# A change to a kernel

A Trainium2 kernel in raw Bass. Each change is traced through the code before it is run; then its result is given, and at the end why.

## The inputs

The reference program's inputs, by name, type and shape:

~~~text
x: float32 [2, 256, 128]
ctx_1024: float32 [2, 512, 128]
mask_1x1xSxS2_ik0: int32 [1, 1, 256, 512]
L0_attn_in_proj_weight: float32 [384, 128]
L0_attn_in_proj_bias: float32 [384]
L0_attn_rel_pos_keys: float32 [33, 128]
L0_attn_out_w: float32 [128, 128]
L0_attn_out_b: float32 [128]
L0_xattn_wq: float32 [128, 128]
L0_xattn_bq: float32 [128]
L0_xattn_wk: float32 [128, 128]
L0_xattn_bk: float32 [128]
L0_xattn_wv: float32 [128, 128]
L0_xattn_bv: float32 [128]
L0_xattn_wo: float32 [128, 128]
L0_xattn_bo: float32 [128]
L0_ffn_gate_w: float32 [128, 8]
L0_ffn_gate_b: float32 [8]
L0_ffn_w1: float32 [8, 128, 512]
L0_ffn_b1: float32 [8, 512]
L0_ffn_w2: float32 [8, 512, 128]
L0_ffn_b2: float32 [8, 128]
L0_ffn_ws1: float32 [128, 512]
L0_ffn_bs1: float32 [512]
L0_ffn_ws2: float32 [512, 128]
L0_ffn_bs2: float32 [128]
~~~

## The kernel

This version passes the check below. Parts that the changes do not touch are left out, as marked.

~~~python
from contextlib import ExitStack
import concourse.bass as bass
from concourse import mybir
F32 = mybir.dt.float32
F32R = mybir.dt.float32r
BF16 = mybir.dt.bfloat16
I32 = mybir.dt.int32
U32 = mybir.dt.uint32
ALU = mybir.AluOpType
ACT = mybir.ActivationFunctionType
AX = mybir.AxisListType
P = 128
B = 2
S = 256
SK = 512
H = 16
D = P // H
NT = B * S // P
QT = S // P
KT = SK // P
E = 8
EX = E + 1
HID = 512
HC = HID // P
GH = 4
NG = H // GH
QROWS = 32
KROWS = 2 + 3 * D
VROWS = 16
STEPS = B * NG
LN_EPS = 1e-5
HEAD_SCALE = float(D) ** -0.5
NEG = -1e9
# ... lines 34 to 39 stand in the diff
_at = 0
for _name, _n in (("in_b", 3 * P), ("rel", 3 * D), ("out_b", P), ("bq", P), ("bv", P), ("bo", P),
                  ("gate_b", E), ("iota", E), ("e", 4), ("minus_half", 4)):
    ROW[_name] = (_at, _at + _n)
    _at += _n
ROW_N = _at
COL = {}
_at = 0
for _name, _n in (("ident", P), ("out_w", P), ("wq", P), ("wo", P), ("gate_w", E), ("b1", EX * HC), ("bk", 1)):
# ... lines 49 to 55 stand in the diff
        def sem(name):
            return ctx.enter_context(nc.semaphore(name))
        def views(region, *shapes):
            out, at = [], 0
            for shape in shapes:
                n = 1
                for k in shape:
                    n *= k
                v = region[:, at:at + n]
                names = "abcd"[:len(shape)]
                if len(shape) > 1:
                    v = v.rearrange(f"p ({' '.join(names)}) -> p {' '.join(names)}", **dict(zip(names, shape)))
                out.append(v)
                at += n
            assert at <= region.shape[1]
            return out
        region_p = sb("region_p", [P, 2 * GH * KT * S])
        region_m = sb("region_m", [P, QT * SK + B * PROJ_W])
        region_n = sb("region_n", [P, QT * SK])
        region_x = sb("region_x", [P, B * S + PROJ_W])
        region_j = sb("region_j", [P, 4 * SK // 2])
# ... lines 77 to 86 left out
        b2r = sb("b2r", [EX, P])
        msk, bias_qkkv = views(region_m, (QT, SK), (B, PROJ_W))
        msk = msk.bitcast(I32)
        w1s = sb("w1s", [P, EX, HID])
        w2s = sb("w2s", [P, EX, HC, P])
# ... lines 92 to 95 left out
        ident = cl("ident")
# ... lines 97 to 106 left out
        res = sb("res", [P, NT, P])
        stats = sb("stats", [P, NT, 6])
        mv = sb("mv", [P, NT, 2])
        vare = sb("vare", [P, NT])
        rstd = sb("rstd", [P, NT])
# ... lines 112 to 123 left out
        kx = sb("kx", [P, NG, GH, B * SK], F32R)
        vx = sb("vx", [P, B * KT, H, VROWS])
        qf = sb("qf", [P, NT, P])
        qx = sb("qx", [P, NT, H, QROWS])
        qx_t = sb("qx_t", [P, NG, NT * P], F32R)
        qm_t = sb("qm_t", [P, 2, S], F32R)
# ... lines 130 to 135 left out
        x2, x2_t = views(region_n, (NT, P), (B, S))
        logit = sb("logit", [P, NT, E])
        top = sb("top", [P, NT, 8])
        topi = sb("topi", [P, NT, 8], U32)
        topf = sb("topf", [P, NT, 2])
        gap = sb("gap", [P, NT])
        e2 = sb("e2", [P, NT])
        den = sb("den", [P, NT])
# ... lines 144 to 155 stand in the diff
        in_x, in_mask, in_w1, in_w2, in_b2 = sem("in_x"), sem("in_mask"), sem("in_w1"), sem("in_w2"), sem("in_b2")
        ones_ready, in_ones, heads_done, kx_rows, out_done = sem("ones_ready"), sem("in_ones"), sem("heads_done"), sem("kx_rows"), sem("out_done")
# ... lines 158 to 165 stand in the diff
        kt_ready, kt_taken = sem("kt_ready"), sem("kt_taken")
        v_ready, v_taken = sem("v_ready"), sem("v_taken")
        kx_zero_v, kx_zero_g, kx_zero_a, vx_pad = sem("kx_zero_v"), sem("kx_zero_g"), sem("kx_zero_a"), sem("vx_pad")
        kl_ready, identb_ready = sem("kl_ready"), sem("identb_ready")
        mbias_ready, mt_ready, mt_taken = sem("mbias_ready"), sem("mt_ready"), sem("mt_taken")
        qx_ready, qxt_ready, qxt_taken = sem("qx_ready"), sem("qxt_ready"), sem("qxt_taken")
        turn_full, turn_free = sem("turn_full"), sem("turn_free")
        s_ready, max_done, negmax_ready = sem("s_ready"), sem("max_done"), sem("negmax_ready")
        st_ready, exp_done = sem("st_ready"), sem("exp_done")
        pv_ready, pv_taken, pv_zero = sem("pv_ready"), sem("pv_taken"), sem("pv_zero")
        x2_ready, comb_ready = sem("x2_ready"), sem("comb_ready")
        gap_ready, e2_ready = sem("gap_ready"), sem("e2_ready")
        up_ready, gelu_done, down_done, acc_done = sem("up_ready"), sem("gelu_done"), sem("down_done"), sem("acc_done")
        fin_ready = sem("fin_ready")
        warm_ready = sem("warm_ready")
        v_chain, g_chain = sem("v_chain"), sem("g_chain")
        inside = {(0, 2): "att_t1", (1, 0): "out_w1", (1, 3): "x1_t1", (2, 0): "q1", (2, 2): "qt2", (2, 3): "qt3",
                  (3, 0): "o0", (6, 0): "att2_t0", (6, 1): "wo0", (7, 0): "x2_t0", (7, 1): "gate0", (7, 3): "o6"}
        for i in range(3, STEPS):
            inside[i, 2] = f"o{i - 2}"
        turns = ["att_t0", "out_w0", "x1_t0", "q0", "qm0"]
        for i in range(STEPS):
# ... lines 188 to 199 stand in the diff
        @block.sync
        def _(sp):
            sp.dma_start(xw[:, :], x_t_w).then_inc(in_xw, 16)
            sp.dma_start(cw[:, :], ctx_w).then_inc(in_cw, 16)
            sp.dma_start(col[:, :], cols).then_inc(in_col, 16)
            sp.dma_start(xtok[:, :, :], x_tok).then_inc(in_x, 16)
            sp.dma_start(msk[:, :, :], mask).then_inc(in_mask, 16)
            sp.wait_ge(ones_ready, 1)
            sp.wait_ge(kx_zero_v, 1)
            sp.wait_ge(kx_zero_a, 1)
            sp.wait_ge(kx_zero_g, 1)
            for g in range(GH):
                sp.dma_start(kx[32 * g:32 * g + 2, :, g, :].bitcast(F32),
                             ones[0:2, :].unsqueeze(1).broadcast_to([2, NG, B * SK])).then_inc(in_ones, 16)
            parts = heads.rearrange("h d j n -> (h d) j n")
            sp.wait_ge(kt_taken, 4)
            for j in (0, 2):
                sp.dma_start(parts[:, j, :], kh_[:, :]).then_inc(heads_done, 16)
            sp.wait_ge(kl_ready, 1)
            sp.dma_start(parts[:, 1, :], kl_[:, :]).then_inc(heads_done, 16)
            sp.wait_ge(heads_done, 16 * 3)
            for g in range(GH):
                sp.dma_start(kx[32 * g + 2:32 * g + KROWS, :, g, :].bitcast(F32),
                             heads.rearrange("(a g) d j n -> g (d j) a n", g=GH)[g]).then_inc(kx_rows, 16)
            sp.dma_start(w1s[:, :, :], w1).then_inc(in_w1, 16)
# ... lines 225 to 230 stand in the diff
            sp.wait_ge(out_done, 16 * B)
        @block.gpsimd
        def _(pool):
            pool.memset(ones[0:2, :], 1.0).then_inc(ones_ready, 1)
            pool.memset(kx[:, 2:4, :, :].bitcast(F32), 0.0).then_inc(kx_zero_g, 1)
            pool.wait_ge(in_row, 16)
            pool.wait_ge(in_x, 16)
            pool.tensor_tensor(xb[:, :, :], xtok[:, :, :], rw("out_b").unsqueeze(1).broadcast_to([P, NT, P]),
                               ALU.add).then_inc(xb_ready, 1)
# ... lines 240 to 242 left out
            pool.tensor_tensor(kl[:, :], kf[:, :], kh[:, :].bitcast(F32), ALU.subtract).then_inc(kl_ready, 1)
            pool.memset(qx[:, :, :, 0:2], 0.0).then_inc(qx_pad, 1)
            pool.memset(qx[:, :, :, 2 + 3 * D:QROWS], 0.0).then_inc(qx_pad, 1)
            pool.memset(vx[:, :, :, D:D + 1], 1.0).then_inc(vx_pad, 1)
            pool.memset(vx[:, :, :, D + 1:VROWS], 0.0).then_inc(vx_pad, 1)
            pool.memset(comb[:, :, E:EX], 1.0).then_inc(vx_pad, 1)
            def inv_sqrt(k, t0):
                pool.wait_ge(var_ready, k)
                pool.tensor_tensor(rstd[:, t0:t0 + 2], vare[:, t0:t0 + 2], rw("minus_half")[:, 0:2], ALU.pow)\
                    .then_inc(rstd_ready, 1)
            def router_exp(b):
# ... lines 254 to 277 stand in the diff
            act.dma_start(row[:, :], rows).then_inc(in_row, 16)
            act.wait_ge(kx_zero_v, 1)
            act.activation(kx[:, 1, :, :], kx[:, 0, :, :].bitcast(F32), ACT.Copy).then_inc(kx_zero_a, 1)
            act.wait_ge(in_col, 16)
            for b in range(B):
                act.wait_ge(kt_ready, b + 1)
                act.activation(kf[:, b * SK:(b + 1) * SK], bank[4 + b][:, :], ACT.Identity, bias=cl("bk"))\
                    .then_inc(kt_taken, 1)
                act.activation(kh[:, b * SK:(b + 1) * SK], bank[4 + b][:, :], ACT.Identity, bias=cl("bk"))\
                    .then_inc(kt_taken, 1)
            def self_exp(t):
                act.wait_ge(sd_ready, t + 1)
                act.activation(se[:, t, :, :], sd[:, t, :, :], ACT.Exp, scale=HEAD_SCALE).then_inc(se_ready, 1)
# ... lines 291 to 300 stand in the diff
                act.wait_ge(pv_ready, i + 1)
                act.activation(ot[:, i % 2, :], bank[6][:, 0:S], ACT.Copy).then_inc(pv_taken, 1)
            self_exp(0)
            take("att_t0", att_t[:, 0:S], turn[:, 0:S])
            for half in range(2):
                act.wait_ge(mt_ready, half + 1)
                act.activation(mbias_t[:, 2 * half:2 * half + 2, :].rearrange("p k q -> p (k q)"),
                               bank[1 + 2 * half][:, :], ACT.Copy).then_inc(mt_taken, 1)
# ... lines 309 to 315 left out
            for i in range(STEPS):
                for g in range(GH):
                    n = GH * i + g
                    act.wait_ge(st_ready, n + 1)
                    if i >= 2:
                        act.wait_ge(pv_ready, i - 1)
# ... lines 322 to 328 left out
                    if what == "att_t1":
                        take(what, att_t[:, S:2 * S], turn[:, 0:S])
                    if what == "x1_t1":
                        take(what, x1_t[:, S:2 * S], turn[:, 0:S])
                    if what in ("qt2", "qt3"):
                        pair = int(what[2]) - 2
                        take(what, qx_t[:, 2 * pair:2 * pair + 2, S:2 * S],
                             turn[:, :].rearrange("p (a q) -> p a q", a=2))
                    if what == "att2_t0":
# ... lines 338 to 369 stand in the diff
                if turn_no[what]:
                    pe.wait_ge(turn_free, turn_no[what])
            pe.wait_ge(warm_ready, 1)
            for k in range(WARM):
                pe.matmul(turn[:, 0:P], ident_b[:, :], ident_b[:, :], start=True, stop=True)
# ... lines 375 to 385 left out
            for b in range(B):
                if b == 1:
                    pe.wait_ge(qkv_taken, 1)
                for k in range(KT):
                    mm = pe.matmul(bank[6 * (1 - b)][:, k * P:(k + 1) * P],
# ... lines 391 to 393 left out
            def masks_t():
                pe.wait_ge(mbias_ready, QT)
                pe.wait_ge(qkv_taken, NT)
                for half in range(2):
                    for k in range(2):
                        for q in range(QT):
                            kt = 2 * half + k
                            mm = pe.transpose(bank[1 + 2 * half][:, (k * QT + q) * P:(k * QT + q + 1) * P],
                                              mbias[:, q, kt * P:(kt + 1) * P], ident)
                    mm.then_inc(mt_ready, 1)
            def turn_tiles(what, src, b):
                turn_begin(what)
                for q in range(QT):
                    mm = pe.transpose(turn[:, q * P:(q + 1) * P], src[:, 2 * b + q, :], ident)
                mm.then_inc(turn_full, 1)
            def turn_product(what, lhs, rhs, n):
                turn_begin(what)
                for q in range(QT):
                    mm = pe.matmul(turn[:, q * P:q * P + n], lhs[:, q * P:(q + 1) * P], rhs, start=True, stop=True)
                mm.then_inc(turn_full, 1)
            def parts_t(dst, b, pair, done):
                for a2 in range(2):
                    for q in range(QT):
                        a = 2 * pair + a2
                        mm = pe.transpose(dst[:, (a2 * QT + q) * P:(a2 * QT + q + 1) * P],
                                          qx[:, 2 * b + q, GH * a:GH * a + GH, :], ident)
                mm.then_inc(done, 1)
            def issue(what):
                b = int(what[-1])
                if what.startswith("att_t"):
                    pe.wait_ge(att_ready, b + 1)
                    turn_tiles(what, att, b)
                elif what.startswith("out_w"):
                    pe.wait_ge(turn_free, full(f"att_t{b}"))
                    turn_product(what, att_t[:, b * S:(b + 1) * S], cl("out_w"), P)
                elif what.startswith("x1_t"):
                    pe.wait_ge(x1_ready, b + 1)
                    turn_tiles(what, x1, b)
                elif what.startswith("qt"):
                    pe.wait_ge(qx_ready, 2)
                    turn_begin(what)
                    parts_t(turn, 1, b - 2, turn_full)
                elif what.startswith("q"):
                    pe.wait_ge(turn_free, full(f"x1_t{b}"))
                    turn_product(what, x1_t[:, b * S:(b + 1) * S], cl("wq"), P)
                elif what.startswith("o"):
                    turn_out(b)
                elif what.startswith("att2_t"):
                    pe.wait_ge(turn_free, full(f"o{NG * (b + 1) - 1}"))
                    turn_tiles(what, att2, b)
                elif what.startswith("wo"):
                    pe.wait_ge(turn_free, full(f"att2_t{b}"))
                    turn_product(what, att2_t[:, :], cl("wo"), P)
                elif what.startswith("x2_t"):
                    pe.wait_ge(x2_ready, b + 1)
                    turn_tiles(what, x2, b)
                elif what.startswith("gate"):
                    pe.wait_ge(turn_free, full(f"x2_t{b}"))
                    turn_product(what, x2_t[:, b, :], cl("gate_w"), E)
# ... lines 453 to 479 left out
            def turn_negmax(i):
# ... lines 481 to 483 left out
                for q in range(QT):
                    mm = pe.transpose(turn[:, q * P:(q + 1) * P], qx[:, 2 * b + q, GH * a:GH * a + GH, :], ident)
                mm.then_inc(turn_full, 1)
            def scores_t(i, g):
# ... lines 488 to 493 left out
                for j in range(2):
# ... lines 495 to 497 left out
                    for k in range(2):
                        at = b * SK + (2 * j + k) * P
                        mm = pe.matmul(bank[pair + j][:, k * S:(k + 1) * S], kx[:, a, g, at:at + P],
                                       qm_t[:, i % 2, :], start=False, stop=(k == 1), skip_group_check=True)
                mm.then_inc(st_ready, 1)
            def values(i):
                b, a = i // NG, i % NG
                pe.wait_ge(exp_done, 2 * GH * (i + 1))
                if i == 0:
                    pe.wait_ge(v_taken, 2)
                    pe.wait_ge(vx_pad, 3)
                    pe.wait_ge(pv_zero, 1)
                if i >= 1:
                    pe.wait_ge(pv_taken, i)
                for k in range(KT):
                    for g in range(GH):
                        mm = pe.matmul(bank[6][32 * g:32 * g + VROWS, 0:S], vx[:, b * KT + k, GH * a + g, :],
                                       pt[:, (GH * i + g) % (2 * GH), k * S:(k + 1) * S],
                                       start=(k == 0), stop=(k == KT - 1))
                mm.then_inc(pv_ready, 1)
            def turn_out(i):
                pe.wait_ge(pv_taken, i + 1)
                turn_begin(f"o{i}")
                for q in range(QT):
                    mm = pe.transpose(turn[:, q * P:(q + 1) * P], ot[:, i % 2, q * P:(q + 1) * P], ident)
# ... lines 523 to 534 left out
            for i in range(STEPS):
                for g in range(GH):
                    if i + 1 < STEPS:
                        if i + 1 == NG and g == 0:
                            pe.wait_ge(turn_free, full("qt3"))
                        scores(i + 1, g)
                    scores_t(i, g)
                    if (i, g) in inside:
                        issue(inside[i, g])
                    if (i, g) == (STEPS - 1, 1):
                        values(i - 1)
                if 1 <= i < STEPS - 1:
                    values(i - 1)
# ... lines 548 to 575 stand in the diff
                turn_begin(f"comb_t{b}")
                for q in range(QT):
                    mm = pe.transpose(turn[0:EX, q * P:(q + 1) * P], comb[:, 2 * b + q, :], ident)
# ... lines 579 to 613 stand in the diff
            def link(ins):
                chain[0] += 1
                ins.then_inc(v_chain, 1)
                dve.wait_ge(v_chain, chain[0])
            def note(ins):
                chain[0] += 1
                ins.then_inc(v_chain, 1)
                return chain[0]
            dve.memset(ident_b[:, :], 0.0).then_inc(warm_ready, 1)
            dve.memset(kx[:, 0, :, :].bitcast(F32), 0.0).then_inc(kx_zero_v, 1)
            dve.wait_ge(in_row, 16)
            in_b, rel = rw("in_b"), rw("rel").rearrange("p (r d) -> p r d", r=3)
            for s in range(B):
                dve.tensor_copy(bias_qkkv[:, s, 0:P], in_b[:, 0:P]).then_inc(v_chain, 1)
                dve.tensor_copy(bias_qkkv[:, s, 3 * P:4 * P], in_b[:, 2 * P:3 * P]).then_inc(v_chain, 1)
# ... lines 629 to 663 left out
            def self_values(t):
# ... lines 665 to 672 left out
                dve.tensor_tensor(att[:, 2 * t:2 * t + 2, :].rearrange("p q n -> p (q n)"),
                                  prod[:, t, 0, :], prod[:, t, 1, :], ALU.add).then_inc(att_ready, 1)
# ... lines 675 to 680 left out
            dve.tensor_scalar(qsc[:, :], any_[:, :], HEAD_SCALE, None, ALU.mult).then_inc(v_chain, 1)
            dve.tensor_scalar(big[:, :], any_[:, :], NEG, None, ALU.mult).then_inc(v_chain, 1)
            chain[0] += 2
            dve.wait_ge(v_chain, chain[0])
            for q in range(QT):
                dve.tensor_scalar(mbias[:, q, :], gone[:, q, :], big[:, q:q + 1], None, ALU.mult)\
                    .then_inc(mbias_ready, 1)
            def context_values(b):
                dve.wait_ge(v_ready, b + 1)
                dve.tensor_tensor(vx[:, b * KT:(b + 1) * KT, :, 0:D],
# ... lines 691 to 699 stand in the diff
                    dve.bn_aggr(mv[:, 2 * b + q, :], stats[:, 2 * b + q, :]).then_inc(v_chain, 1)
                chain[0] += 2
# ... lines 702 to 712 stand in the diff
                        chain[0] += 1
                ins.then_inc(done, 1)
            def residual(b):
                dve.wait_ge(turn_full, full(f"out_w{b}"))
                dve.wait_ge(xb_ready, 1)
                dve.tensor_tensor(res[:, 2 * b:2 * b + 2, :], turn[:, 0:S].rearrange("p (q n) -> p q n", q=QT),
                                  xb[:, 2 * b:2 * b + 2, :], ALU.add).then_inc(turn_free, 1)
            def split_q(b):
                dve.wait_ge(turn_full, full(f"q{b}"))
                for q in range(QT):
                    ins = dve.scalar_tensor_tensor(qf[:, 2 * b + q, :], turn[:, q * P:(q + 1) * P], qsc[:, q:q + 1],
                                                   bqs[:, q, :], ALU.mult, ALU.add)
                    if q == 0:
                        ins.then_inc(v_chain, 1)
                        chain[0] += 1
                        dve.wait_ge(v_chain, chain[0])
                ins.then_inc(turn_free, 1)
                dve.wait_ge(turn_free, full(f"q{b}"))
# ... lines 731 to 762 left out
            def neg_max(i):
# ... lines 764 to 773 left out
                for q in range(QT):
                    ins = dve.scalar_tensor_tensor(low[:, q].bitcast(F32R), m[:, q].unsqueeze(2), -1.0, high[:, q],
# ... lines 776 to 785 left out
            def take_out(i):
                b, a = i // NG, i % NG
                dve.wait_ge(turn_full, full(f"o{i}"))
                o = turn[:, 0:S].rearrange("p (q g r) -> p q g r", q=QT, g=GH)
                link(dve.reciprocal(orec[:, :, :].unsqueeze(3), o[:, :, :, D:D + 1]))
                dst = att2[:, 2 * b:2 * b + 2, a * GH * D:(a + 1) * GH * D].rearrange("p q (g d) -> p q g d", g=GH)
                dve.tensor_tensor(dst, o[:, :, :, 0:D], orec[:, :, :].unsqueeze(3).broadcast_to([P, QT, GH, D]),
                                  ALU.mult).then_inc(turn_free, 1)
            def after_attention(b):
                dve.wait_ge(turn_full, full(f"wo{b}"))
                dve.wait_ge(x1b_ready, 1)
                dve.tensor_tensor(res[:, 2 * b:2 * b + 2, :], turn[:, 0:S].rearrange("p (q n) -> p q n", q=QT),
                                  x1b[:, 2 * b:2 * b + 2, :], ALU.add).then_inc(turn_free, 1)
                dve.wait_ge(turn_free, full(f"wo{b}"))
                norm(3 + b, b, x2, x2_ready)
            def x2_low(b):
                dve.wait_ge(x2t_ready, b + 1)
                dve.wait_ge(turn_free, full(f"x2_t{b}"))
                dve.tensor_tensor(x2l[:, b, :], x2_t[:, b, :], x2h[:, b, :].bitcast(F32), ALU.subtract)\
                    .then_inc(x2l_ready, 1)
            def router(b):
                two = slice(2 * b, 2 * b + 2)
                dve.wait_ge(turn_full, full(f"gate{b}"))
                dve.tensor_tensor(logit[:, two, :], turn[:, 0:S].rearrange("p (q n) -> p q n", q=QT)[:, :, 0:E],
                                  rw("gate_b").unsqueeze(1).broadcast_to([P, QT, E]), ALU.add).then_inc(turn_free, 1)
                dve.wait_ge(turn_free, full(f"gate{b}"))
                for t in range(2 * b, 2 * b + 2):
                    link(dve.max(top[:, t, :], logit[:, t, :]))
                    link(dve.max_index(topi[:, t, :], top[:, t, :], logit[:, t, :]))
                dve.tensor_copy(topf[:, two, :], topi[:, two, 0:2]).then_inc(v_chain, 1)
                chain[0] += 1
                dve.tensor_tensor(gap[:, two], top[:, two, 1], top[:, two, 0], ALU.subtract).then_inc(gap_ready, 1)
            def router_end(b):
                two = slice(2 * b, 2 * b + 2)
                dve.wait_ge(e2_ready, b + 1)
                link(dve.tensor_scalar(den[:, two], e2[:, two], 1.0, None, ALU.add))
                link(dve.reciprocal(gw[:, two, 0], den[:, two]))
                link(dve.tensor_tensor(gw[:, two, 1], e2[:, two], gw[:, two, 0], ALU.mult))
                for t in range(2 * b, 2 * b + 2):
                    link(dve.tensor_scalar(hot[:, t, :], rw("iota"), topf[:, t, 0:1], gw[:, t, 0:1],
                                           ALU.is_equal, ALU.mult))
                    link(dve.tensor_scalar(comb[:, t, 0:E], rw("iota"), topf[:, t, 1:2], gw[:, t, 1:2],
                                           ALU.is_equal, ALU.mult))
                    ins = dve.tensor_tensor(comb[:, t, 0:E], comb[:, t, 0:E], hot[:, t, :], ALU.add)
                    if t == 2 * b:
# ... lines 831 to 854 stand in the diff
            neg_max(0)
            take_negmax(0)
            for i in range(STEPS):
                for g in range(GH):
                    if i + 1 < STEPS:
                        row_max(i + 1, g)
                    what = inside.get((i, g - 1), "")
                    if (i, g) == (1, 0):
                        context_values(0)
                        dve.wait_ge(v_taken, 2)
                        dve.memset(bank[6][:, 0:S], 0.0).then_inc(pv_zero, 1)
                    if what == "out_w1":
                        residual(1)
                        dve.wait_ge(turn_free, full("out_w1"))
# ... lines 869 to 877 left out
                    if (i, g) == (7, 0):
                        norm_end(3, 0, x2, x2_ready)
                    if what == "gate0":
                        x2_low(0)
                        router(0)
                        router_end(0)
                if i + 1 < STEPS:
# ... lines 885 to 911 stand in the diff
    import concourse.bacc as bacc
    from concourse.bass_utils import run_bass_kernel_spmd
    def a(name):
        return np.asarray(inputs[name])
    x, c = a("x"), a("ctx_1024")
    w = a("L0_attn_in_proj_weight").T
    arrays = {
# ... lines 919 to 932 left out
        "w2": np.concatenate([a("L0_ffn_w2"), a("L0_ffn_ws2")[None]], axis=0)
              .reshape(EX, HC, P, P).transpose(2, 0, 1, 3),
    }
    arrays = {k: np.ascontiguousarray(v) for k, v in arrays.items()}
    nc = bacc.Bacc("TRN2", target_bir_lowering=False, num_devices=1)
    aps = {k: nc.dram_tensor(k, v.shape, mybir.dt.from_np(v.dtype), kind="ExternalInput").ap()
           for k, v in arrays.items()}
# ... lines 940 to 945 stand in the diff
~~~

## The check

Each version is built for the chip and then run in the instruction-level simulator with its race detector on. The run must end, and the outputs must be finite and agree with the reference within bounds. A version can fail by a data race, a semaphore race, a deadlock, NaN or inf, wrong values, a read of memory that it has not written, or a refusal by the build. The simulator fills memory that was never written with NaN and refuses most reads of bytes that still belong to an earlier tile.

## Change 1, to the kernel above

~~~diff
--- before.py
+++ after.py
@@ -34,6 +34,8 @@
 LOWEST = -3.0e38
 WARM = 32
 KEEP = (8, 2, 3, 4, 2, 6, 3, 2, 6)
+SPLIT_FROM = 4
+IN_STEPS = 15
 REL = 16
 PROJ_W = 4 * P
 ROW = {}
@@ -49,7 +51,7 @@
     COL[_name] = (_at, _at + _n)
     _at += _n
 COL_N = _at
-def decoder_layer(nc, x_t_w, x_tok, ctx_w, cols, rows, b2_rows, mask, w1, w2, heads, out):
+def decoder_layer(nc, x_t_w, x_tok, ctx_w, cols, rows, b2_rows, mask, w1, w2, heads, weights, out):
     with ExitStack() as ctx:
         def sb(name, shape, dt=F32):
             return ctx.enter_context(nc.sbuf_tensor(name, shape, dt))
@@ -144,12 +146,21 @@
         gw = sb("gw", [P, NT, 2])
         hot = sb("hot", [P, NT, E])
         comb = sb("comb", [P, NT, EX])
-        hs, acc, fin = views(region_m, (4, S), (NT, P), (NT, P))
-        kx_flat = kx[:, :, :, :].rearrange("p a g n -> p (a g n)")
-        w1h = [kx_flat[:, 2 * HID * e:2 * HID * e + HID] for e in range(EX)]
-        w1l = [kx_flat[:, 2 * HID * e + HID:2 * HID * (e + 1)] for e in range(EX)]
-        x2h, x2l = [kx_flat[:, 2 * HID * EX + B * S * k:2 * HID * EX + B * S * (k + 1)]
-                    .rearrange("p (b n) -> p b n", b=B) for k in range(2)]
+        hs, acc, fin = views(region_m, (4, S), (B, S), (NT, P))
+        spare = sb("spare", [P, HID], F32R)
+        qx_flat = qx_t[:, :, :].rearrange("p a n -> p (a n)")
+        x2h, x2l = [qx_flat[:, B * S * k:B * S * (k + 1)].rearrange("p (b n) -> p b n", b=B) for k in range(2)]
+        [tmp] = views(region_j, (S,))
+        h_high, h_low = [qx[:, 2 * k:2 * k + 2, :, :].bitcast(F32R).rearrange("p t h r -> p (t h r)")
+                         .rearrange("p (u n) -> p u n", u=4) for k in range(2)]
+        chunk = [kx[:, a, g, 0:HID] for a in range(NG) for g in range(GH)]
+        chunk += [kx[:, a, g, SK:SK + HID] for a in range(NG - 1) for g in range(GH)]
+        chunk += [qx_flat[:, (2 + k) * HID:(3 + k) * HID] for k in range(2)]
+        chunk += [kx[:, NG - 1, g, SK:SK + HID] for g in range(GH)]
+        chunk += [qm_t[:, :, :].rearrange("p k n -> p (k n)"), spare[:, :]]
+        order = [E] + list(range(E))
+        w_high, w_low = chunk[0::2], chunk[1::2]
+        cb = pt[:, 0:4, :].rearrange("p s n -> p (s n)").rearrange("p (b e n) -> p b e n", b=B, e=E)
         bank = [ctx.enter_context(nc.psum_tensor(f"bank{i}", [P, 512], F32)) for i in range(8)]
         turn = bank[7]
         in_row, in_xw, in_cw, in_col = sem("in_row"), sem("in_xw"), sem("in_cw"), sem("in_col")
@@ -158,8 +169,12 @@
         qkv_ready, qkv_taken = sem("qkv_ready"), sem("qkv_taken")
         sd_ready, se_ready = sem("sd_ready"), sem("se_ready")
         gone_ready, qx_pad = sem("gone_ready"), sem("qx_pad")
-        w1h_ready, w1l_ready, x2t_ready, x2l_ready = (
-            sem("w1h_ready"), sem("w1l_ready"), sem("x2t_ready"), sem("x2l_ready"))
+        wh_ready, wl_ready, x2t_ready, x2l_ready = (
+            sem("wh_ready"), sem("wl_ready"), sem("x2t_ready"), sem("x2l_ready"))
+        comb_stored = sem("comb_stored")
+        cb_ready = [sem(f"cb_ready{j}") for j in range(E // 2)]
+        high_by_v, high_by_a, low_by_v, low_by_g = sem("high_by_v"), sem("high_by_a"), sem("low_by_v"), sem("low_by_g")
+        mul_done = sem("mul_done")
         att_ready = sem("att_ready")
         var_ready, rstd_ready = sem("var_ready"), sem("rstd_ready")
         x1_ready, xb_ready, x1b_ready = sem("x1_ready"), sem("xb_ready"), sem("x1b_ready")
@@ -188,12 +203,15 @@
             turns += [inside[i, g] for g in range(GH) if (i, g) in inside]
             if i + 1 < STEPS:
                 turns.append(f"qm{i + 1}")
-        turns += ["o7", "comb_t0", "b20", "att2_t1", "wo1", "x2_t1", "gate1", "comb_t1", "b21"]
+        later = {1: "o7", 3: "att2_t1", 6: "wo1", 8: "b20", 10: "x2_t1", 13: "gate1", 18: "comb_t1",
+                 38: "fin0", 44: "b21"}
+        turns += ["comb_t0"] + [later[u] for u in sorted(later)] + ["fin1"]
+        taken = {u + 4: what for u, what in later.items()}
         turn_no = {what: k for k, what in enumerate(turns)}
         def full(what):
             return turn_no[what] + 1
         UNITS = B * EX * HC
-        AHEAD = 3
+        AHEAD = 4
         block = ctx.enter_context(nc.Block())
         def score_bank(n):
             return bank[(0, 1, 4, 5)[n % 4]] if n < 2 * GH else bank[n % 2]
@@ -225,6 +243,15 @@
             sp.dma_start(b2r[:, :], b2_rows).then_inc(in_b2, 16)
             sp.dma_start(w2s[:, :, :, :], w2).then_inc(in_w2, 16)
             for b in range(B):
+                sp.wait_ge(turn_free, full(f"comb_t{b}"))
+                sp.dma_start(weights[b], comb_t[0:E, 0:S]).then_inc(comb_stored, 16)
+                sp.wait_ge(comb_stored, 16 * (b + 1))
+                sp.wait_ge(pv_ready, STEPS - 1)
+                for e in range(0, E, 2):
+                    sp.dma_start(cb[:, b, e:e + 2, :].rearrange("p e n -> p (e n)"),
+                                 weights[b, e:e + 2, :].rearrange("e n -> (e n)").unsqueeze(0)
+                                 .broadcast_to([P, 2 * S])).then_inc(cb_ready[e // 2], 16)
+            for b in range(B):
                 sp.wait_ge(fin_ready, b + 1)
                 sp.dma_start(out[b].rearrange("(t p) d -> p t d", p=P), fin[:, 2 * b:2 * b + 2, :])\
                     .then_inc(out_done, 16)
@@ -254,24 +281,37 @@
                 pool.wait_ge(gap_ready, b + 1)
                 pool.tensor_tensor(e2[:, 2 * b:2 * b + 2], rw("e")[:, 0:2], gap[:, 2 * b:2 * b + 2], ALU.pow)\
                     .then_inc(e2_ready, 1)
-            def w1_low(e):
-                pool.wait_ge(w1h_ready, e + 1)
-                pool.tensor_tensor(w1l[e], w1s[:, e, :], w1h[e].bitcast(F32), ALU.subtract).then_inc(w1l_ready, 1)
+            def weights_low(m):
+                pool.wait_ge(wh_ready, m + 1)
+                src = w1s[:, order[m // 2], :] if m % 2 == 0 else \
+                    w2s[:, order[m // 2], :, :].rearrange("p c n -> p (c n)")
+                pool.tensor_tensor(w_low[m], src, w_high[m].bitcast(F32), ALU.subtract).then_inc(wl_ready, 1)
             inv_sqrt(1, 0)
             inv_sqrt(2, 2)
             pool.wait_ge(x1_ready, 2)
             pool.tensor_tensor(x1b[:, :, :], x1[:, :, :], rw("bo").unsqueeze(1).broadcast_to([P, NT, P]),
                                ALU.add).then_inc(x1b_ready, 1)
-            for e in range(0, 4):
-                w1_low(e)
-            inv_sqrt(3, 0)
-            for e in range(4, 8):
-                w1_low(e)
-            router_exp(0)
-            w1_low(8)
-            inv_sqrt(4, 2)
-            router_exp(1)
-            inv_sqrt(5, 0)
+            for m in range(IN_STEPS):
+                weights_low(m)
+                if m == 10:
+                    inv_sqrt(3, 0)
+                if m == 13:
+                    router_exp(0)
+            for u in range(UNITS):
+                if u % 2 == 0:
+                    pool.wait_ge(high_by_v, u // 2 + 1)
+                    if u >= 4:
+                        pool.wait_ge(down_done, u - 3)
+                    pool.tensor_tensor(h_low[:, u % 4, :], hs[:, u % 4, :], h_high[:, u % 4, :].bitcast(F32),
+                                       ALU.subtract).then_inc(low_by_g, 1)
+                if u == 11:
+                    inv_sqrt(4, 2)
+                if u in (13, 14, 15):
+                    weights_low(2 + u)
+                if u == 17:
+                    router_exp(1)
+                if u == 43:
+                    inv_sqrt(5, 0)
             inv_sqrt(6, 2)
         @block.scalar
         def _(act):
@@ -291,10 +331,19 @@
             def take(what, dst, src):
                 act.wait_ge(turn_full, full(what))
                 act.activation(dst, src, ACT.Copy).then_inc(turn_free, 1)
+            def weights_high(m):
+                src = w1s[:, order[m // 2], :] if m % 2 == 0 else \
+                    w2s[:, order[m // 2], :, :].rearrange("p c n -> p (c n)")
+                act.activation(w_high[m], src, ACT.Copy).then_inc(wh_ready, 1)
             def take_x2(b):
                 act.wait_ge(turn_full, full(f"x2_t{b}"))
                 act.activation(x2_t[:, b, :], turn[:, 0:S], ACT.Copy).then_inc(x2t_ready, 1)
                 act.activation(x2h[:, b, :], turn[:, 0:S], ACT.Copy).then_inc(turn_free, 1)
+            def unit_high(u):
+                act.wait_ge(gelu_done, u + 1)
+                if u >= 4:
+                    act.wait_ge(down_done, u - 3)
+                act.activation(h_high[:, u % 4, :], hs[:, u % 4, :], ACT.Copy).then_inc(high_by_a, 1)
             def take_values(i):
                 if i >= 2:
                     act.wait_ge(turn_full, full(f"o{i - 2}"))
@@ -338,32 +387,39 @@
                         take(what, att2_t[:, :], turn[:, 0:S])
                     if what == "x2_t0":
                         take_x2(0)
-                    e = GH * (i - 5) + g
-                    if e == 0:
+                    m = GH * (i - SPLIT_FROM) + g
+                    if m == 0:
                         act.wait_ge(in_w1, 16)
-                    if 0 <= e < EX:
-                        act.wait_ge(st_ready, GH * (5 + e // GH))
-                        act.activation(w1h[e], w1s[:, e, :], ACT.Copy).then_inc(w1h_ready, 1)
+                        act.wait_ge(in_w2, 16)
+                    if 0 <= m < IN_STEPS:
+                        weights_high(m)
                     if (i, g) == (STEPS - 1, 2):
                         take_values(STEPS - 2)
             for u in range(UNITS):
-                b, e, hc = u // (EX * HC), u // HC % EX, u % HC
+                e, hc = order[u // HC % EX], u % HC
                 act.wait_ge(up_ready, u + 1)
                 if u >= 4:
-                    act.wait_ge(down_done, u - 3)
+                    act.wait_ge(low_by_v if u % 2 else low_by_g, (u - 4) // 2 + 1)
                 act.activation(hs[:, u % 4, :], bank[u % 4][:, 0:S], ACT.Gelu,
                                bias=col[:, COL["b1"][0] + e * HC + hc:COL["b1"][0] + e * HC + hc + 1])\
                     .then_inc(gelu_done, 1)
+                if u % 2 == 0 and u:
+                    unit_high(u - 1)
+                if u == 0:
+                    take("comb_t0", comb_t[0:EX, :], turn[0:EX, 0:S])
                 if u == 1:
                     take_values(STEPS - 1)
-                if u == 4:
-                    take("comb_t0", comb_t[0:EX, :], turn[0:EX, 0:S])
-                if u == 8:
-                    take("att2_t1", att2_t[:, :], turn[:, 0:S])
-                if u == 16:
+                what = taken.get(u)
+                if what == "att2_t1":
+                    take(what, att2_t[:, :], turn[:, 0:S])
+                if what == "x2_t1":
                     take_x2(1)
-                if u == 26:
-                    take("comb_t1", comb_t[0:EX, :], turn[0:EX, 0:S])
+                if what == "comb_t1":
+                    act.wait_ge(comb_stored, 16)
+                    take(what, comb_t[0:EX, :], turn[0:EX, 0:S])
+                if u in (11, 12, 13):
+                    weights_high(4 + u)
+            unit_high(UNITS - 1)
         @block.tensor
         def _(pe):
             def turn_begin(what):
@@ -548,28 +604,34 @@
                 if i + 1 < STEPS:
                     turn_negmax(i + 1)
             def up(u):
-                b, e, hc = u // (EX * HC), u // HC % EX, u % HC
+                b, o, hc = u // (EX * HC), u // HC % EX, u % HC
                 if u >= 4:
                     pe.wait_ge(gelu_done, u - 3)
                 if hc == 0 and b == 0:
-                    pe.wait_ge(w1l_ready, e + 1)
+                    pe.wait_ge(wl_ready, 2 * o + 1)
                 if u % (EX * HC) == 0:
                     pe.wait_ge(turn_free, full(f"x2_t{b}"))
                     pe.wait_ge(x2l_ready, b + 1)
-                for k, (w, v) in enumerate(((w1h, x2h), (w1h, x2l), (w1l, x2h))):
-                    mm = pe.matmul(bank[u % 4][:, 0:S], w[e][:, hc * P:(hc + 1) * P], v[:, b, :],
-                                   start=(k == 0), stop=(k == 2))
+                w = slice(hc * P, (hc + 1) * P)
+                for k, (lhs, rhs) in enumerate(((w_high, x2h), (w_high, x2l), (w_low, x2h))):
+                    mm = pe.matmul(bank[u % 4][:, 0:S], lhs[2 * o][:, w], rhs[:, b, :], start=(k == 0), stop=(k == 2))
                 mm.then_inc(up_ready, 1)
             def down(u):
-                b, e, hc = u // (EX * HC), u // HC % EX, u % HC
-                o = u // HC
-                pe.wait_ge(gelu_done, u + 1)
-                if hc == 0 and o >= 2:
-                    pe.wait_ge(acc_done, o - 1)
-                for q in range(QT):
-                    mm = pe.matmul(bank[4 + o % 2][:, q * P:(q + 1) * P], hs[:, u % 4, q * P:(q + 1) * P],
-                                   w2s[:, e, hc, :], start=(hc == 0 and q == 0), stop=(hc == HC - 1),
-                                   skip_group_check=True)
+                b, o, hc = u // (EX * HC), u // HC % EX, u % HC
+                n = u // HC
+                if hc == 0 and b == 0:
+                    pe.wait_ge(wl_ready, 2 * o + 2)
+                if hc == 0 and n >= 3:
+                    pe.wait_ge(mul_done, n - 2)
+                if n == 2 and hc == 0:
+                    pe.wait_ge(pv_taken, STEPS)
+                pe.wait_ge(high_by_a if u % 2 else high_by_v, u // 2 + 1)
+                w = slice(hc * P, (hc + 1) * P)
+                for k, (lhs, rhs) in enumerate(((w_high, h_high), (w_low, h_high), (w_high, h_low))):
+                    if k == 2:
+                        pe.wait_ge(low_by_v if u % 2 else low_by_g, u // 2 + 1)
+                    mm = pe.matmul(bank[4 + n % 3][:, 0:S], lhs[2 * o + 1][:, w], rhs[:, u % 4, :],
+                                   start=(hc == 0 and k == 0), stop=(hc == HC - 1 and k == 2))
                 mm.then_inc(down_done, 1)
             def turn_comb(b):
                 pe.wait_ge(comb_ready, b + 1)
@@ -579,35 +641,36 @@
                 mm.then_inc(turn_full, 1)
             def turn_b2(b):
                 pe.wait_ge(turn_free, full(f"comb_t{b}"))
-                turn_product(f"b2{b}", comb_t[0:EX, :], b2r[:, :], P)
+                turn_begin(f"b2{b}")
+                pe.matmul(turn[:, 0:S], b2r[:, :], comb_t[0:EX, :], start=True, stop=True).then_inc(turn_full, 1)
+            def turn_fin(b):
+                pe.wait_ge(acc_done, (EX + 1) * (b + 1))
+                turn_begin(f"fin{b}")
+                for q in range(QT):
+                    mm = pe.transpose(turn[:, q * P:(q + 1) * P], acc[:, b, q * P:(q + 1) * P], ident)
+                mm.then_inc(turn_full, 1)
             pe.wait_ge(max_done, 2 * GH * STEPS)
-            for u in range(AHEAD):
-                up(u)
+            pe.wait_ge(in_b2, 16)
+            up(0)
+            up(1)
+            turn_comb(0)
             values(STEPS - 1)
-            pe.wait_ge(in_w2, 16)
-            pe.wait_ge(in_b2, 16)
+            up(2)
+            up(3)
             for u in range(UNITS):
+                down(u)
+                what = later.get(u, "")
+                if what.startswith("comb_t"):
+                    turn_comb(1)
+                elif what.startswith("b2"):
+                    turn_b2(int(what[-1]))
+                elif what.startswith("fin"):
+                    turn_fin(0)
+                elif what:
+                    issue(what)
                 if u + AHEAD < UNITS:
                     up(u + AHEAD)
-                down(u)
-                if u == 1:
-                    issue("o7")
-                if u == 2:
-                    turn_comb(0)
-                if u == 4:
-                    turn_b2(0)
-                if u == 6:
-                    issue("att2_t1")
-                if u == 9:
-                    issue("wo1")
-                if u == 14:
-                    issue("x2_t1")
-                if u == 17:
-                    issue("gate1")
-                if u == 24:
-                    turn_comb(1)
-                if u == 27:
-                    turn_b2(1)
+            turn_fin(1)
         @block.vector
         def _(dve):
             chain = [0]
@@ -691,9 +754,9 @@
                                   bank[6 * (1 - b)][:, :].rearrange("p (k h d) -> p k h d", k=KT, h=H),
                                   rw("bv").rearrange("p (h d) -> p h d", h=H).unsqueeze(1)
                                   .broadcast_to([P, KT, H, D]), ALU.add).then_inc(v_taken, 1)
-            def norm(k, b, dst, done):
-                for q in range(QT):
-                    dve.bn_stats(stats[:, 2 * b + q, :], res[:, 2 * b + q, :]).then_inc(v_chain, 1)
+            def norm(k, b, dst, done, src=None):
+                for q in range(QT):
+                    dve.bn_stats(stats[:, 2 * b + q, :], src[:, q, :] if src is not None else res[:, 2 * b + q, :]).then_inc(v_chain, 1)
                 chain[0] += 2
                 dve.wait_ge(v_chain, chain[0])
                 for q in range(QT):
@@ -702,11 +765,11 @@
                 dve.wait_ge(v_chain, chain[0])
                 dve.tensor_scalar(vare[:, 2 * b:2 * b + 2], mv[:, 2 * b:2 * b + 2, 1], LN_EPS, None, ALU.add)\
                     .then_inc(var_ready, 1)
-            def norm_end(k, b, dst, done):
+            def norm_end(k, b, dst, done, src=None):
                 dve.wait_ge(rstd_ready, k)
                 for q in range(QT):
                     t = 2 * b + q
-                    ins = dve.tensor_scalar(dst[:, t, :], res[:, t, :], mv[:, t, 0:1], rstd[:, t:t + 1],
+                    ins = dve.tensor_scalar(dst[:, t, :], src[:, q, :] if src is not None else res[:, t, :], mv[:, t, 0:1], rstd[:, t:t + 1],
                                             ALU.subtract, ALU.mult)
                     if q == 0:
                         ins.then_inc(v_chain, 1)
@@ -831,24 +894,51 @@
                         link(ins)
                 ins.then_inc(comb_ready, 1)
                 dve.wait_ge(comb_ready, b + 1)
-            def acc_init(b):
+            def acc_bias(b):
                 dve.wait_ge(turn_full, full(f"b2{b}"))
-                dve.tensor_tensor(acc[:, 2 * b:2 * b + 2, :], turn[:, 0:S].rearrange("p (q n) -> p q n", q=QT),
-                                  x2[:, 2 * b:2 * b + 2, :], ALU.add).then_inc(turn_free, 1)
+                dve.wait_ge(acc_done, acc_no[0])
+                dve.tensor_tensor(acc[:, b, :], turn[:, 0:S], acc[:, b, :], ALU.add).then_inc(turn_free, 1)
                 dve.wait_ge(turn_free, full(f"b2{b}"))
-            def accumulate(o):
-                b, e = o // EX, o % EX
-                if o:
-                    dve.wait_ge(acc_done, o)
-                dve.wait_ge(down_done, HC * (o + 1))
-                dst = res if e == EX - 1 else acc
-                for q in range(QT):
-                    t = 2 * b + q
-                    ins = dve.scalar_tensor_tensor(dst[:, t, :], bank[4 + o % 2][:, q * P:(q + 1) * P],
-                                                   comb[:, t, e:e + 1], acc[:, t, :], ALU.mult, ALU.add)
-                    if q == 0:
-                        link(ins)
-                ins.then_inc(acc_done, 1)
+                dve.engine_nop().then_inc(acc_done, 1)
+                acc_no[0] += 1
+            acc_no = [0]
+            def accumulate(n):
+                b, o = n // EX, n % EX
+                dve.wait_ge(down_done, HC * (n + 1))
+                src = bank[4 + n % 3][:, 0:S]
+                if o == 0:
+                    dve.tensor_tensor(acc[:, b, :], src, x2_t[:, b, :], ALU.add).then_inc(mul_done, 1)
+                else:
+                    if o % 2:
+                        dve.wait_ge(cb_ready[o // 2], 16 * (b + 1))
+                    if acc_no[0]:
+                        dve.wait_ge(acc_done, acc_no[0])
+                    dve.tensor_tensor(tmp[:, :], src, cb[:, b, order[o], :], ALU.mult).then_inc(mul_done, 1)
+            def accumulate_end(n):
+                b, o = n // EX, n % EX
+                dve.wait_ge(mul_done, n + 1)
+                if o == 0:
+                    return
+                dve.wait_ge(acc_done, acc_no[0])
+                dve.tensor_tensor(acc[:, b, :], tmp[:, :], acc[:, b, :], ALU.add).then_inc(acc_done, 1)
+                acc_no[0] += 1
+            def unit_parts(u):
+                if u >= 4:
+                    dve.wait_ge(down_done, u - 3)
+                if u % 2 == 0:
+                    dve.wait_ge(gelu_done, u + 1)
+                    dve.tensor_copy(h_high[:, u % 4, :], hs[:, u % 4, :]).then_inc(high_by_v, 1)
+                else:
+                    dve.wait_ge(high_by_a, u // 2 + 1)
+                    dve.tensor_tensor(h_low[:, u % 4, :], hs[:, u % 4, :], h_high[:, u % 4, :].bitcast(F32),
+                                      ALU.subtract).then_inc(low_by_v, 1)
+            def last_norm(b):
+                dve.wait_ge(turn_full, full(f"fin{b}"))
+                norm(5 + b, b, fin, fin_ready, turn[:, 0:S].rearrange("p (q n) -> p q n", q=QT))
+            def last_norm_end(b):
+                norm_end(5 + b, b, fin, fin_ready, turn[:, 0:S].rearrange("p (q n) -> p q n", q=QT))
+                dve.wait_ge(fin_ready, b + 1)
+                dve.engine_nop().then_inc(turn_free, 1)
             dve.wait_ge(mbias_ready, QT)
             for g in range(GH):
                 row_max(0, g)
@@ -885,27 +975,35 @@
                     neg_max(i + 1)
                     take_negmax(i + 1)
             take_out(6)
-            take_out(7)
-            acc_init(0)
-            accumulate(0)
-            after_attention(1)
-            accumulate(1)
-            norm_end(4, 1, x2, x2_ready)
-            accumulate(2)
-            accumulate(3)
-            x2_low(1)
-            router(1)
-            router_end(1)
-            accumulate(4)
-            accumulate(5)
-            acc_init(1)
-            for o in range(6, B * EX):
-                accumulate(o)
-                if o == EX - 1 or o == 2 * EX - 1:
-                    b = o // EX
-                    dve.wait_ge(acc_done, o + 1)
-                    norm(5 + b, b, fin, fin_ready)
-                    norm_end(5 + b, b, fin, fin_ready)
+            for u in range(UNITS):
+                unit_parts(u)
+                what = taken.get(u)
+                if what == "o7":
+                    take_out(7)
+                if what == "wo1":
+                    after_attention(1)
+                if u == 12:
+                    norm_end(4, 1, x2, x2_ready)
+                if what in ("b20", "b21"):
+                    acc_bias(int(what[-1]))
+                if what == "gate1":
+                    x2_low(1)
+                    router(1)
+                if u == 19:
+                    router_end(1)
+                if what == "fin0":
+                    last_norm(0)
+                if u == 44:
+                    last_norm_end(0)
+                if u % HC == 3 and u >= 7:
+                    accumulate(u // HC - 1)
+                if u % HC == 0 and u >= 8:
+                    accumulate_end(u // HC - 2)
+            accumulate_end(B * EX - 2)
+            accumulate(B * EX - 1)
+            accumulate_end(B * EX - 1)
+            last_norm(1)
+            last_norm_end(1)
 _OUT = ((B, S, P), "float32")
 def kernel(**inputs):
     import numpy as np
@@ -940,6 +1038,7 @@
     aps["rows"] = aps["rows"].broadcast_to([P, ROW_N])
     y = nc.dram_tensor("y", _OUT[0], F32, kind="ExternalOutput").ap()
     heads = nc.dram_tensor("heads", (H, D, 3, B * SK), F32, kind="Internal").ap()
-    decoder_layer(nc, *aps.values(), heads, y)
+    weights = nc.dram_tensor("weights", (B, E, S), F32, kind="Internal").ap()
+    decoder_layer(nc, *aps.values(), heads, weights, y)
     r = run_bass_kernel_spmd(nc, [arrays], core_ids=[0])
     return r.results[0]["y"]
~~~

### Trace

1. Hunks in diff order.
- Constants `SPLIT_FROM = 4`, `IN_STEPS = 15`, and a DRAM argument `weights`.
- Buffers: `acc` becomes (B, S), and `spare` is new. `x2h`/`x2l` move to `qx_t`, `h_high`/`h_low` overlay `qx`, `w_high`/`w_low` overlay `kx`, `qx_t`, `qm_t` and `spare`, `cb` overlays `pt`, and `tmp` overlays `region_j`.
- Semaphores: `wh_ready`, `wl_ready`, `comb_stored`, `cb_ready[4]`, `high_by_*`, `low_by_*`, `mul_done`.
- Turns: `later`, `taken`, `AHEAD = 4`.
- SP: stores `comb_t` to DRAM and broadcasts it into `cb`.
- Pool: `weights_low`, and a unit loop writing `h_low`.
- ACT: `weights_high`, `unit_high`, new waits in the gelu loop.
- PE: three-product `up` and `down`, banks 4 to 6, `turn_fin`.
- DVE: `acc_bias`, `accumulate`, `accumulate_end`, `unit_parts`, `last_norm`.

2. Sizes. `region_m` holds 1024 + 1024 = 2048 words; the views need 4·256 + 2·256 + 4·128 = 2048. `qx` has 4·16·32 = 2048 words, and `h_high` and `h_low` take 1024 each. `cb` needs 2·8·256 = 4096, which is four of `pt`'s 1024-word slots. `chunk` has 16 + 12 + 2 + 4 + 2 = 36 entries, hence 18 pairs for m = 0..17. `spare` adds 2 KiB per partition; the SBUF total cannot be formed from the printed lines.

3. Are weight chunks written while scores still read them? At (4, 0), m = 0 writes `kx[:, 0, 0, 0:512]`, batch 0 columns. ACT has just waited `st_ready` 17, and matmuls complete in program order, so steps 0 to 3 are over. m = 8 at (6, 0) takes batch 1, a = 0, last read in step 4. m = 12 at (7, 0) takes a = 2 of step 6, behind `st_ready` 29. m = 14 at (7, 2) takes `qx_t` a = 2 and 3, whose readers `scores(7)` were issued in step 6. m = 15..17 come after `st_ready` 32. Pool's low halves wait `wh_ready`, so they inherit this order.

4. Is `cb` loaded over live `pt` data? Slots 0..3 belong to even steps and `values(6)` reads them last. SP executes `sp.wait_ge(pv_ready, STEPS - 1)`, value 7, before the broadcast. `values(7)` uses slots 4..7. The DRAM store is ordered by `comb_stored`, at full 16s. `comb_t` is overwritten at ACT u = 22 only after `act.wait_ge(comb_stored, 16)`, and b20 precedes comb_t1 on PE.

5. Turn order. After step 7 PE issues comb_t0, o7 (u = 1), att2_t1 (3), wo1 (6), b20 (8), x2_t1 (10), gate1 (13), comb_t1 (18), fin0 (38), b21 (44), fin1. The `turns` list is the same sequence, and each has one `turn_free` increment.

6. Unit pipeline, first trips. PE issues up 0..3. `down(0)` needs `high_by_v` 1 from DVE's copy, then `low_by_g` 1 from Pool. `down(1)` needs `high_by_a` 1 from `unit_high(1)`, run on ACT after gelu(2); up(2) is already issued. At u = 4 ACT waits `low_by_g` 1 before overwriting `hs` slot 0. These advance. Bank 6 in `down` is first used at n = 2, behind `pv_taken` 8.

7. A middle trip. PE at u = 10 issues x2_t1 and needs `x2_ready` 2, given by DVE's `norm_end` at u = 12. DVE there needs `gelu_done` 13, hence up(12), issued by PE at u = 8. At u = 11 it needs `unit_high(11)`, run on ACT after gelu(12). Both are reachable, so no cycle here. gate1 at PE u = 13 needs ACT's take at u = 14, and up(14) was issued at the end of PE u = 10.

8. Now count `acc_done`. The printed increments are `dve.engine_nop().then_inc(acc_done, 1)` in `acc_bias` and the final add in `accumulate_end`. For o = 0, `accumulate` increments `mul_done`, and `accumulate_end` executes `return`. One batch therefore gives 8 increments (o = 1..8) plus one for the bias, which is 9 with EX = 9.

9. Does that match `pe.wait_ge(acc_done, (EX + 1) * (b + 1))`? For b = 0 the wait asks for 10. `accumulate_end(1)` runs at DVE u = 12 just after `acc_bias(0)`, so the value is 2 there. `accumulate_end(8)` runs at u = 40 (40 // 4 − 2 = 8) and brings it to 9.

10. Could a batch 1 increment supply the tenth? `accumulate_end(9)` at u = 44 returns because o = 0. The next increment is `acc_bias(1)` at u = 48. DVE must first pass u = 42, where `taken` gives fin0 and `last_norm(0)` executes `dve.wait_ge(turn_full, full("fin0"))`. Only PE's `turn_fin(0)` raises that count, and PE stands in front of its transposes on `acc_done` 10.

11. Does PE reach that wait, and is there another source of the increment? fin0 stands at u = 38 in PE's loop. `accumulate_end(8)` needs `accumulate(8)`, run at DVE u = 39 with `down_done` 36, which is met at PE u = 35. DVE u = 40 and 41 need `down_done` 37 and 38 and gelus for ups issued by PE u = 38; u = 41's `unit_high(41)` follows gelu(42), for which up(42) would be issued after fin0 at PE u = 38.

12. Step 11 makes DVE stop at u = 41 rather than at 42: up(42) is behind `turn_fin(0)`. DVE has already executed u = 40, so `acc_done` is 9 either way. A required 9 would let PE continue, so this lookahead is no fault; the required 10 does the blocking. The removed DVE lines were the old `acc_done` increments, and no other engine's printed code raises the semaphore.

13. Remaining places. `cb_ready[o // 2]` with odd o matches e = o − 1, and batch 1 needs 32. `tmp` is reused only after `acc_done`. Other users of `region_j` stand in left-out lines. In the final trip `turn_fin(1)` would ask for 20 while 18 exist.

14. Ranking. Nothing printed before u = 38 shows an unordered access or unwritten read. The count of 9 against a wait for 10 holds on every schedule: PE waits on DVE's tenth increment, while DVE waits on work queued behind that PE wait. ACT, Pool and SP then starve too. The forecast is a deadlock at `turn_fin(0)`.

Verdict before the run: it deadlocks (chance of passing: 3 in 100).

### Result

The version failed with a semaphore race.

~~~text
SemaphoreRace: SP (I-91) increments semaphore 126:cb_ready1 from 16 to 32 and is not ordered after DVE (I-2886)'s wait for it >= 16, which can be met by SP (I-83) (incremented it to 16) and also by this update: on hardware the wait may pass after either.
~~~

## Trying a fix

The message sets DVE's batch 0 wait, `cb_ready1` at least 16, against SP's batch 1 broadcast, I-91, raising it to 32; I-83 is the batch 0 broadcast. DVE waits in `accumulate(3)` at u = 19, after `router_end(1)` in that trip. `router_end(1)` releases `comb_t1`, so I-91 can follow without DVE's wait having passed, and SP never waits for I-83. Semaphores 2 and 3, waited on at u = 27 and 35, share the slip; semaphore 0, at u = 11, precedes `router_end(1)`. The added SP loop set it off. SP must wait for each semaphore's first 16 before reissuing; that orders the later update after the counted ones without delaying DVE. The separate deadlock of steps 8 to 12 remains: 9 increments against `(EX + 1) * (b + 1)`.

~~~diff
--- before.py
+++ after.py
@@ -249,4 +249,6 @@
                 sp.wait_ge(pv_ready, STEPS - 1)
                 for e in range(0, E, 2):
+                    if b:
+                        sp.wait_ge(cb_ready[e // 2], 16 * b)
                     sp.dma_start(cb[:, b, e:e + 2, :].rearrange("p e n -> p (e n)"),
                                  weights[b, e:e + 2, :].rearrange("e n -> (e n)").unsqueeze(0)
@@ -645,5 +647,5 @@
                 pe.matmul(turn[:, 0:S], b2r[:, :], comb_t[0:EX, :], start=True, stop=True).then_inc(turn_full, 1)
             def turn_fin(b):
-                pe.wait_ge(acc_done, (EX + 1) * (b + 1))
+                pe.wait_ge(acc_done, EX * (b + 1))
                 turn_begin(f"fin{b}")
                 for q in range(QT):
~~~

SP's new waits need only its own batch 0 broadcasts, which nothing in batch 1 blocks, so they add no cycle. The `acc_done` waits become 9 and 18, the counts that eight adds and one bias give per batch; DVE reaches 9 at u = 40 without up(42). The tenth increment follows `fin0`, so that wait is not raced. No space is added. The remaining risk is an overlay in left-out lines or a fault in the later trips, not yet run. Chance of passing: 83 in 100.

The patched version passed the check.

The patched version passed; it was not run on a chip. The race report is gone, as are the 10 and 20 that PE awaited; neither hunk was run alone, so the hang rests on the count. The patch cures the reuse, since SP waits for each full first count. It gives up only overlap between the two batches' loads. The wait on `cb_ready[0]` adds order that DVE's u = 11 wait already supplied, so "SP must wait for each semaphore's first 16" was stricter than the rule. A separate semaphore for each batch would meet the rule too.

## Why change 1 failed

The deciding rule is for a wait for at least a count: an increment that it did not count is safe when ordered after the wait, or after the increments that the wait counted. `cb_ready` had neither order for its later indices. Before the change the multiply read `comb` straight from SBUF, so there was no broadcast and no semaphore to reuse.

The second fault has a plainer rule: a wait above the number of increments that can come before it never ends. The old `accumulate` raised `acc_done` on every call, while the new `accumulate_end` returns early for o = 0.

On a chip, the Trainium skill's DMA page says two DMAs in flight on one semaphore can fill a count together before the first has landed. In the failing version SP never waits for batch 0's load, so stale `cb` is possible; how often is not run.

The trace in hindsight. Step 13 is where the race was passed over: "`cb_ready[o // 2]` with odd o matches e = o − 1, and batch 1 needs 32." It checked the values, not whether the second load follows the first wait or the first load. Step 4 ordered the bytes of `cb` and `comb_t` but not the reuse of the semaphore. Comparing `if u == 19: router_end(1)` with `accumulate(u // HC - 1)` below it, and following `comb_t1` to SP, would have shown it. Step 14's "Nothing printed before u = 38 shows an unordered access" missed the hazard and so ranked the wrong fault first.

The `acc_done` fault of steps 8 to 12 holds on a recount. The reported run stopped at the race and does not show that hang.

To carry over. When one DMA semaphore is raised again for a second batch, check that the second DMA's issue is ordered after the consumer's wait for the first value, or after the first DMA's completion, for each semaphore separately. After finding a later deadlock, still check earlier waits for a race that would be reported first.
